# Order of the Vector engine's opening work in the shared token stage: layer-norm moments, first tiles and the first low-half cut

A Trainium2 kernel in raw Bass, reviewed for correctness before it was run.

## The reference

~~~python
import numpy as np
import jax
import jax.numpy as jnp
def _softmax(x, axis=-1):
    return jax.nn.softmax(x, axis=axis)
def _gelu(x):
    return jax.nn.gelu(x, approximate=True)
def _silu(x):
    return jax.nn.silu(x)
def _sigmoid(x):
    return jax.nn.sigmoid(x)
def _layernorm(x, axis=-1, eps=1e-05):
    m = jnp.mean(x, axis=axis, keepdims=True)
    v = jnp.var(x, axis=axis, keepdims=True)
    return (x - m) / jnp.sqrt(v + eps)
def _scatter_add(tgt, idx, src, axis=0):
    return tgt.at[idx].add(src)
def _segment_sum(src, seg, n):
    return jax.ops.segment_sum(src, seg, n)
kernel_name = 'mk_hybrid_d1_jaxref_r8_de7de4'
def setup_inputs(seed: int=0):
    np.random.seed(seed)
    _w = jnp.asarray
    def _L0_attn_a_setup():
        import jax, jax.numpy as jnp
        import numpy as np
        D_MODEL, N_HEADS, LATENT, ROPE = (512, 128, 64, 64)
        HEAD_DIM = D_MODEL // N_HEADS
        B, S = (2, 128)
        key = jax.random.key(seed)
        ks = jax.random.split(key, 9)
        def w(k, i, o):
            return jax.random.normal(k, (i, o), dtype=jnp.float32) * (1.0 / np.sqrt(i))
        return {'x': jax.random.normal(ks[0], (B, S, D_MODEL), dtype=jnp.float32), 'Wq_down': w(ks[1], D_MODEL, LATENT), 'Wq_up': w(ks[2], LATENT, N_HEADS * HEAD_DIM), 'Wq_rope': w(ks[3], D_MODEL, N_HEADS * ROPE), 'Wkv_down': w(ks[4], D_MODEL, LATENT), 'Wk_up': w(ks[5], LATENT, N_HEADS * HEAD_DIM), 'Wv_up': w(ks[6], LATENT, N_HEADS * HEAD_DIM), 'Wk_rope': w(ks[7], D_MODEL, ROPE), 'Wo': w(ks[8], N_HEADS * HEAD_DIM, D_MODEL)}
    _L0_attn_a_in = _L0_attn_a_setup()
    def _L0_attn_b_setup():
        import jax, jax.numpy as jnp
        import numpy as np
        B, S, HID = (2, 256, 512)
        H, P, N, G, K = (128, 64, 128, 8, 4)
        INTER = H * P
        CONV_DIM = INTER + 2 * G * N
        CHUNK = 128
        EPS = 1e-05
        DT_MIN, DT_MAX = (0.0, 100.0)
        def _segsum(a):
            c = a.shape[-1]
            s = jnp.cumsum(a, axis=-1)
            diff = s[..., :, None] - s[..., None, :]
            mask = jnp.tril(jnp.ones((c, c), dtype=bool))
            return jnp.where(mask, diff, -jnp.inf)
        key = jax.random.key(seed)
        ks = jax.random.split(key, 4)
        proj = INTER + CONV_DIM + H
        return {'x': jax.random.normal(ks[0], (B, S, HID), jnp.float32), 'in_proj_w': jax.random.normal(ks[1], (proj, HID), jnp.float32) * 0.02, 'conv_w': jax.random.normal(ks[2], (CONV_DIM, 1, K), jnp.float32) * 0.2, 'conv_b': jnp.zeros((CONV_DIM,), jnp.float32), 'dt_bias': jnp.ones((H,), jnp.float32), 'A_log': jnp.log(jnp.arange(1, H + 1, dtype=jnp.float32)), 'D': jnp.ones((H,), jnp.float32), 'norm_w': jnp.ones((INTER,), jnp.float32), 'out_proj_w': jax.random.normal(ks[3], (HID, INTER), jnp.float32) * 0.02}
    _L0_attn_b_in = _L0_attn_b_setup()
    def _L0_ffn_setup():
        import jax, jax.numpy as jnp
        import numpy as np
        B_, S, D_IN, D_OUT = (4, 256, 512, 512)
        N, RANK, ALPHA = (8, 16, 32)
        SCALE = ALPHA / RANK
        key = jax.random.key(seed)
        kx, ka, kb, kw, kbias = jax.random.split(key, 5)
        x = jax.random.normal(kx, (B_, S, D_IN), dtype=jnp.float32)
        lora_A = jax.random.normal(ka, (N, RANK, D_IN), dtype=jnp.float32) * (1.0 / np.sqrt(D_IN))
        lora_B = jax.random.normal(kb, (N, D_OUT, RANK), dtype=jnp.float32) * (1.0 / np.sqrt(RANK))
        W = jax.random.normal(kw, (D_OUT, D_IN), dtype=jnp.float32) * (1.0 / np.sqrt(D_IN))
        bias = jax.random.normal(kbias, (D_OUT,), dtype=jnp.float32) * 0.01
        lora_weights = jnp.full((N,), 1.0 / N, dtype=jnp.float32)
        return {'x': x, 'lora_A': lora_A, 'lora_B': lora_B, 'W': W, 'bias': bias, 'lora_weights': lora_weights}
    _L0_ffn_in = _L0_ffn_setup()
    _d = {'L0_attn_a_x': _L0_attn_a_in['x'], 'L0_attn_a_Wq_down': _L0_attn_a_in['Wq_down'], 'L0_attn_a_Wq_up': _L0_attn_a_in['Wq_up'], 'L0_attn_a_Wq_rope': _L0_attn_a_in['Wq_rope'], 'L0_attn_a_Wkv_down': _L0_attn_a_in['Wkv_down'], 'L0_attn_a_Wk_up': _L0_attn_a_in['Wk_up'], 'L0_attn_a_Wv_up': _L0_attn_a_in['Wv_up'], 'L0_attn_a_Wk_rope': _L0_attn_a_in['Wk_rope'], 'L0_attn_a_Wo': _L0_attn_a_in['Wo'], 'L0_attn_b_in_proj_w': _L0_attn_b_in['in_proj_w'], 'L0_attn_b_conv_w': _L0_attn_b_in['conv_w'], 'L0_attn_b_conv_b': _L0_attn_b_in['conv_b'], 'L0_attn_b_dt_bias': _L0_attn_b_in['dt_bias'], 'L0_attn_b_A_log': _L0_attn_b_in['A_log'], 'L0_attn_b_D': _L0_attn_b_in['D'], 'L0_attn_b_norm_w': _L0_attn_b_in['norm_w'], 'L0_attn_b_out_proj_w': _L0_attn_b_in['out_proj_w'], 'L0_ffn_lora_A': _L0_ffn_in['lora_A'], 'L0_ffn_lora_B': _L0_ffn_in['lora_B'], 'L0_ffn_W': _L0_ffn_in['W'], 'L0_ffn_bias': _L0_ffn_in['bias'], 'L0_ffn_lora_weights': _L0_ffn_in['lora_weights']}
    _x0 = _d['L0_attn_a_x']
    _d['L0_attn_a_x'] = jax.random.normal(jax.random.fold_in(jax.random.key(seed), 1), (4, 256, 512), dtype=_x0.dtype)
    del _x0
    return _d
def reference(L0_attn_a_x, L0_attn_a_Wq_down, L0_attn_a_Wq_up, L0_attn_a_Wq_rope, L0_attn_a_Wkv_down, L0_attn_a_Wk_up, L0_attn_a_Wv_up, L0_attn_a_Wk_rope, L0_attn_a_Wo, L0_attn_b_in_proj_w, L0_attn_b_conv_w, L0_attn_b_conv_b, L0_attn_b_dt_bias, L0_attn_b_A_log, L0_attn_b_D, L0_attn_b_norm_w, L0_attn_b_out_proj_w, L0_ffn_lora_A, L0_ffn_lora_B, L0_ffn_W, L0_ffn_bias, L0_ffn_lora_weights):
    def _L0_attn_a_ref(x, Wq_down, Wq_up, Wq_rope, Wkv_down, Wk_up, Wv_up, Wk_rope, Wo):
        import jax, jax.numpy as jnp
        import numpy as np
        D_MODEL, N_HEADS, LATENT, ROPE = (512, 128, 64, 64)
        HEAD_DIM = D_MODEL // N_HEADS
        B, S = (2, 128)
        b, s, _ = x.shape
        c_q = x @ Wq_down
        c_kv = x @ Wkv_down
        q_c = (c_q @ Wq_up).reshape(b, s, N_HEADS, HEAD_DIM)
        q_r = (x @ Wq_rope).reshape(b, s, N_HEADS, ROPE)
        k_c = (c_kv @ Wk_up).reshape(b, s, N_HEADS, HEAD_DIM)
        v_c = (c_kv @ Wv_up).reshape(b, s, N_HEADS, HEAD_DIM)
        k_r = x @ Wk_rope
        scale = jnp.asarray((HEAD_DIM + ROPE) ** 0.5, x.dtype)
        scores = (jnp.einsum('bqhd,bkhd->bhqk', q_c, k_c) + jnp.einsum('bqhd,bkd->bhqk', q_r, k_r)) / scale
        attn = jax.nn.softmax(scores, axis=-1)
        out = jnp.einsum('bhqk,bkhd->bqhd', attn, v_c)
        out = out.reshape(b, s, N_HEADS * HEAD_DIM)
        return out @ Wo
    def _L0_attn_b_ref(x, in_proj_w, conv_w, conv_b, dt_bias, A_log, D, norm_w, out_proj_w):
        import jax, jax.numpy as jnp
        import numpy as np
        B, S, HID = (2, 256, 512)
        H, P, N, G, K = (128, 64, 128, 8, 4)
        INTER = H * P
        CONV_DIM = INTER + 2 * G * N
        CHUNK = 128
        EPS = 1e-05
        DT_MIN, DT_MAX = (0.0, 100.0)
        def _segsum(a):
            c = a.shape[-1]
            s = jnp.cumsum(a, axis=-1)
            diff = s[..., :, None] - s[..., None, :]
            mask = jnp.tril(jnp.ones((c, c), dtype=bool))
            return jnp.where(mask, diff, -jnp.inf)
        b, s, _ = x.shape
        proj = jnp.einsum('bsd,ed->bse', x, in_proj_w)
        gate = proj[..., :INTER]
        hBC = proj[..., INTER:INTER + CONV_DIM]
        dt = proj[..., INTER + CONV_DIM:]
        xc = jnp.transpose(hBC, (0, 2, 1))
        xc = jax.lax.conv_general_dilated(xc, conv_w, (1,), [(K - 1, 0)], dimension_numbers=('NCH', 'OIH', 'NCH'), feature_group_count=CONV_DIM)
        xc = xc + conv_b[None, :, None]
        hBC = jax.nn.silu(jnp.transpose(xc, (0, 2, 1)))
        hs = hBC[..., :INTER].reshape(b, s, H, P)
        Bm = hBC[..., INTER:INTER + G * N].reshape(b, s, G, N)
        Cm = hBC[..., INTER + G * N:].reshape(b, s, G, N)
        A = -jnp.exp(A_log)
        dt = jnp.clip(jax.nn.softplus(dt + dt_bias), DT_MIN, DT_MAX)
        rep = H // G
        Bh = jnp.repeat(Bm, rep, axis=2)
        Ch = jnp.repeat(Cm, rep, axis=2)
        nc = s // CHUNK
        xch = (hs * dt[..., None]).reshape(b, nc, CHUNK, H, P)
        Bc = Bh.reshape(b, nc, CHUNK, H, N)
        Cc = Ch.reshape(b, nc, CHUNK, H, N)
        A_dt = (dt * A).reshape(b, nc, CHUNK, H).transpose(0, 3, 1, 2)
        A_cum = jnp.cumsum(A_dt, axis=-1)
        L = jnp.exp(_segsum(A_dt))
        Y_diag = jnp.einsum('bzlhn,bzshn,bhzls,bzshp->bzlhp', Cc, Bc, L, xch)
        decay_states = jnp.exp(A_cum[..., -1:] - A_cum)
        states = jnp.einsum('bzlhn,bhzl,bzlhp->bzhpn', Bc, decay_states, xch)
        states_p = jnp.concatenate([jnp.zeros_like(states[:, :1]), states], axis=1)
        A_last = jnp.pad(A_cum[..., -1], ((0, 0), (0, 0), (1, 0)))
        decay_chunk = jnp.exp(_segsum(A_last))
        new_states = jnp.einsum('bhzc,bchpn->bzhpn', decay_chunk, states_p)
        prev = new_states[:, :-1]
        Y_off = jnp.einsum('bzlhn,bzhpn,bhzl->bzlhp', Cc, prev, jnp.exp(A_cum))
        Y = (Y_diag + Y_off).reshape(b, s, H, P) + hs * D[None, None, :, None]
        y = Y.reshape(b, s, INTER)
        g = y * jax.nn.silu(gate)
        gg = g.reshape(b, s, G, INTER // G)
        var = jnp.mean(gg * gg, axis=-1, keepdims=True)
        gg = gg * jax.lax.rsqrt(var + EPS)
        out = gg.reshape(b, s, INTER) * norm_w
        return jnp.einsum('bsi,oi->bso', out, out_proj_w)
    def _L0_ffn_ref(x, lora_A, lora_B, W, bias, lora_weights):
        import jax, jax.numpy as jnp
        import numpy as np
        B_, S, D_IN, D_OUT = (4, 256, 512, 512)
        N, RANK, ALPHA = (8, 16, 32)
        SCALE = ALPHA / RANK
        h = jnp.einsum('bsd,nrd->nbsr', x, lora_A)
        coef = (SCALE * lora_weights)[:, None, None]
        lora_out = jnp.einsum('nbsr,nor->bso', h, lora_B * coef)
        base = jnp.einsum('bsd,od->bso', x, W) + bias
        return base + lora_out
    x = L0_attn_a_x
    x = x + _L0_attn_a_ref(_layernorm(x, axis=-1), L0_attn_a_Wq_down, L0_attn_a_Wq_up, L0_attn_a_Wq_rope, L0_attn_a_Wkv_down, L0_attn_a_Wk_up, L0_attn_a_Wv_up, L0_attn_a_Wk_rope, L0_attn_a_Wo)
    x = x + _L0_ffn_ref(_layernorm(x, axis=-1), L0_ffn_lora_A, L0_ffn_lora_B, L0_ffn_W, L0_ffn_bias, L0_ffn_lora_weights)
    x = x + _L0_attn_b_ref(_layernorm(x, axis=-1), L0_attn_b_in_proj_w, L0_attn_b_conv_w, L0_attn_b_conv_b, L0_attn_b_dt_bias, L0_attn_b_A_log, L0_attn_b_D, L0_attn_b_norm_w, L0_attn_b_out_proj_w)
    x = x + _L0_ffn_ref(_layernorm(x, axis=-1), L0_ffn_lora_A, L0_ffn_lora_B, L0_ffn_W, L0_ffn_bias, L0_ffn_lora_weights)
    return x
_drawn_inputs = setup_inputs
def setup_inputs(seed=0):
    import zlib
    import numpy as np
    out = dict(_drawn_inputs(seed))
    spreads = {'L0_attn_b_conv_b': (0.0, 0.1),
     'L0_attn_b_dt_bias': (1.0, 0.6),
     'L0_attn_b_D': (1.0, 0.2),
     'L0_attn_b_norm_w': (1.0, 0.2),
     'L0_ffn_lora_weights': (0.125, 0.2)}
    factors = {'L0_attn_b_A_log': 8.0, 'L0_ffn_bias': 6.679}
    for name, (base, spread) in spreads.items():
        noise = np.random.default_rng([zlib.crc32(name.encode()), seed]).standard_normal(out[name].shape)
        drawn = base * np.exp(spread * noise) if base else spread * noise
        out[name] = jnp.asarray(drawn.astype(out[name].dtype))
    for name, factor in factors.items():
        out[name] = (out[name] * factor).astype(out[name].dtype)
    return out
~~~

## The kernel before

This version passed the check below.

Parts that the change does not touch are left out, as marked.

~~~python
import math
from contextlib import ExitStack
import concourse.bass as bass
from concourse import mybir
ds = bass.ds
F32 = mybir.dt.float32
F16 = mybir.dt.float16
BF16 = mybir.dt.bfloat16
ALU = mybir.AluOpType
ACT = mybir.ActivationFunctionType
AX = mybir.AxisListType
P = 128
TOK = 1024
TT = TOK // P
D = 512
DC = D // P
NB = 4
HALF = 512
PAIRS = 64
GROUPS = 8
GP = PAIRS // GROUPS
INTER = 8192
EPS = 1e-5
XS = 256.0
WS = 256.0
QS = 16.0
CREDIT = 3
# ... lines 28 to 33 left out
def build(nc, d, out):
    with ExitStack() as ctx:
        def sb(name, shape, dt=F32, c=ctx):
            return c.enter_context(nc.sbuf_tensor(name, shape, dt))
# ... lines 38 to 46 left out
        m.sem = lambda name: ctx.enter_context(nc.semaphore(name))
# ... lines 48 to 51 left out
        m.bank = [ctx.enter_context(nc.psum_tensor(f"bank{i}", [P, 512], F32)) for i in range(8)]
        weff_kept = nc.dram_tensor("weff_kept", [2, P, DC, D], F16, kind="Internal").ap()
# ... lines 54 to 56 left out
            setup(nc, m, d, weff)
            with ExitStack() as c:
                attention(nc, m, d, c)
            with ExitStack() as c:
                token_stage(nc, m, "ffn1", c, weights=weff, bias=m.bias, weights_to=weff_kept)
        with ExitStack() as c:
            state_space(nc, m, d, c)
        with ExitStack() as c:
            weff = [sb(f"weff_again_{p}", [P, DC, D], F16, c=c) for p in "hl"]
            token_stage(nc, m, "ffn2", c, weights=weff, bias=m.bias, weights_from=weff_kept)
        stored = m.sem("stored")
        with nc.Block() as block:
            @block.sync
            def _(sp):
                sp.dma_start(out.rearrange("b s d -> (b s) d").rearrange("(t p) d -> p t d", p=P),
                             m.x[:, :, :]).then_inc(stored, 16)
                sp.wait_ge(stored, 16)
def setup(nc, m, d, weff_p):
    with ExitStack() as c:
        def sb(name, shape, dt=F32):
            return c.enter_context(nc.sbuf_tensor(name, shape, dt))
        def sem(name):
            return m.sem(name)
        w_raw, weff = sb("w_raw", [P, DC, D]), sb("weff", [P, DC, D])
        lora_a = sb("lora_a", [P, D])
        lora_b = sb("lora_b", [P, DC, P])
        lora_w = sb("lora_w", [P, 1])
        scaled_b = sb("scaled_b", [P, D])
        s_x, s_w, s_la, s_lb, s_lw = (sem(f"set_{n}_landed") for n in ("x", "w", "a", "b", "lw"))
        cleared, ident_ready = sem("ident_cleared"), sem("ident_ready")
        b_turned, b_scaled = sem("lora_b_turned"), sem("lora_b_scaled")
        w_turned, w_copied = sem("w_turned"), sem("w_copied")
        lora_ready, added = sem("lora_ready"), sem("lora_added")
        lw2, weff_hi, weff_lo = sem("lora_w_doubled"), sem("weff_hi"), sem("weff_lo")
        with nc.Block() as block:
            @block.sync
            def _(sp):
                sp.dma_start(w_raw[:, :, :], d["L0_ffn_W"].rearrange("(t p) d -> p t d", p=P)).then_inc(s_w, 16)
                sp.dma_start(lora_a[:, :], d["L0_ffn_lora_A"].rearrange("n r d -> (n r) d")).then_inc(s_la, 16)
                for t in range(DC):
                    sp.dma_start(lora_b[:, t, :].rearrange("p (n r) -> p n r", n=8),
                                 d["L0_ffn_lora_B"][:, t * P:(t + 1) * P, :].rearrange("n p r -> p n r")
                                 ).then_inc(s_lb, 16)
                for n in range(8):
                    sp.dma_start(lora_w[16 * n:16 * n + 16, :],
                                 d["L0_ffn_lora_weights"][n:n + 1].partition_broadcast(16)).then_inc(s_lw, 16)
                sp.dma_start(m.bias[:, :], d["L0_ffn_bias"].partition_broadcast(P)).then_inc(s_x, 16)
                sp.dma_start(m.x[:, :, :], d["L0_attn_a_x"].rearrange("b s d -> (b s) d")
                             .rearrange("(t p) d -> p t d", p=P)).then_inc(s_x, 16)
                for s in m.stage_sems:
                    sp.sem_inc(s, 2)
                sp.wait_ge(s_x, 32)
            @block.gpsimd
            def _(pool):
                nc.gpsimd.memset(m.ident[:, :], 0.0).then_inc(cleared, 1)
                nc.gpsimd.memset(m.identb[:, :], 0.0).then_inc(cleared, 1)
                nc.gpsimd.memset(m.ones[:, :], 1.0)
                nc.gpsimd.memset(m.eps[:, :], EPS)
                pool.wait_ge(cleared, 2)
                for t in (m.ident, m.identb):
                    nc.gpsimd.affine_select(out=t[:, :], in_=t[:, :], compare_op=ALU.not_equal, fill=1.0,
                                            base=0, pattern=[[-1, P]], channel_multiplier=1
                                            ).then_inc(ident_ready, 1)
            @block.tensor
            def _(pe):
                pe.wait_ge(ident_ready, 2)
                pe.wait_ge(s_lb, 16 * DC)
                for t in range(DC):
                    last = nc.tensor.transpose(m.bank[0][:, t * P:(t + 1) * P], lora_b[:, t, :], m.ident[:, :])
                last.then_inc(b_turned, 1)
                pe.wait_ge(s_w, 16)
                for c_ in range(DC):
                    if c_ >= 2:
                        pe.wait_ge(w_copied, c_ - 1)
                    for t in range(DC):
                        last = nc.tensor.transpose(m.bank[1 + c_ % 2][:, t * P:(t + 1) * P],
                                                   w_raw[:, t, c_ * P:(c_ + 1) * P], m.ident[:, :])
                    last.then_inc(w_turned, 1)
                pe.wait_ge(b_scaled, 1)
                pe.wait_ge(s_la, 16)
                for c_ in range(DC):
                    nc.tensor.matmul(m.bank[3 + c_][:, :], lora_a[:, c_ * P:(c_ + 1) * P], scaled_b[:, :],
                                     start=True, stop=True).then_inc(lora_ready, 1)
            @block.scalar
            def _(act):
                for c_ in range(DC):
                    act.wait_ge(w_turned, c_ + 1)
                    nc.scalar.activation(weff[:, c_, :], m.bank[1 + c_ % 2][:, :], ACT.Copy
                                         ).then_inc(w_copied, 1)
                for c_ in range(DC):
                    act.wait_ge(added, c_ + 1)
                    nc.scalar.activation(weff_p[0][:, c_, :], weff[:, c_, :], ACT.Copy, scale=WS).then_inc(weff_hi, 1)
            @block.vector
            def _(dve):
                dve.wait_ge(s_lw, 16 * 8)
                nc.vector.tensor_scalar(lora_w[:, :], lora_w[:, :], 2.0, None, ALU.mult).then_inc(lw2, 1)
                dve.wait_ge(b_turned, 1)
                dve.wait_ge(lw2, 1)
                nc.vector.tensor_scalar(scaled_b[:, :], m.bank[0][:, :], lora_w[:, 0:1], None,
                                        ALU.mult).then_inc(b_scaled, 1)
                for c_ in range(DC):
                    dve.wait_ge(lora_ready, c_ + 1)
                    dve.wait_ge(w_copied, c_ + 1)
                    nc.vector.tensor_tensor(weff[:, c_, :], weff[:, c_, :], m.bank[3 + c_][:, :],
                                            ALU.add).then_inc(added, 1)
                for c_ in range(DC):
                    dve.wait_ge(weff_hi, c_ + 1)
                    nc.vector.scalar_tensor_tensor(weff_p[1][:, c_, :], weff[:, c_, :], WS, weff_p[0][:, c_, :],
                                                   ALU.mult, ALU.subtract).then_inc(weff_lo, 1)
def token_stage(nc, m, name, c, split=False, weights=None, bias=None, heads_out=None,
                weights_to=None, weights_from=None, loads=None):
    def sb(n, shape, dt=F32):
        return c.enter_context(nc.sbuf_tensor(f"{name}_{n}", shape, dt))
    stats = sb("stats", [P, TT, 6])
    moments = sb("moments", [P, TT, 2])
    rstd = sb("rstd", [P, TT])
    recip = sb("recip", [P, 2, P]) if heads_out is not None else None
    tile_n = [sb(f"tile{k}", [P, D]) for k in range(2)]
    parts = isinstance(weights, list)
    if parts:
        tile_p = [[sb(f"turned_{p}{k}", [P, DC, P], F16) for p in "hl"] for k in range(2)]
    else:
        tile_t = [sb(f"turned{k}", [P, DC, P]) for k in range(2)]
    ln = heads_out is None
    batches = ((0, 2), (2, TT))
    (stats_done, moments_done, sd_done, rstd_done, recip_done, normed, turned, hi_done, taken, product, added,
     bias_added) = m.stage_sems
    was = dict(m.stage_counts)
    for s, on, n in ((stats_done, ln, TT), (moments_done, ln, TT), (sd_done, ln, 2), (rstd_done, ln, 2),
                     (recip_done, not ln, TT), (normed, True, TT), (turned, True, TT), (hi_done, split or parts, TT),
                     (taken, True, TT), (product, not split, TT), (added, not split, TT),
                     (bias_added, bias is not None, TT)):
        m.stage_counts[s] += n if on else 0
    with nc.Block() as block:
        @block.sync
        def _(sp):
            if loads is not None:
                loads(sp)
            if weights_to is not None:
                for p in range(2):
                    sp.dma_start(weights_to[p], weights[p][:, :, :]).then_inc(m.weff_moved, 16)
                sp.wait_ge(m.weff_moved, 32)
            if weights_from is not None:
                for p in range(2):
                    sp.dma_start(weights[p][:, :, :], weights_from[p]).then_inc(m.weff_moved, 16)
        @block.vector
        def _(dve):
            def take_moments(tiles):
                for t in tiles:
                    nc.vector.bn_stats(stats[:, t, :], m.x[:, t, :]).then_inc(stats_done, 1)
                for t in tiles:
                    dve.wait_ge(stats_done, was[stats_done] + t + 1)
                    nc.vector.bn_aggr(moments[:, t, :], stats[:, t, :]).then_inc(moments_done, 1)
            def invert(n):
                cols = slice(*batches[n])
                dve.wait_ge(sd_done, was[sd_done] + n + 1)
                nc.vector.reciprocal(rstd[:, cols], rstd[:, cols]).then_inc(rstd_done, 1)
                dve.wait_ge(rstd_done, was[rstd_done] + n + 1)
            def normalise(t, k):
                dve.wait_ge(turned, was[turned] + t - 1)
                if ln:
                    nc.vector.tensor_scalar(tile_n[k][:, :], m.x[:, ds(t, 1), :], moments[:, ds(t, 1), 0],
                                            rstd[:, ds(t, 1)], ALU.subtract, ALU.mult).then_inc(normed, 1)
                else:
                    nc.vector.reciprocal(recip[:, k:k + 1, :], heads_out[:, ds(t, 1), :, 4]
                                         ).then_inc(recip_done, 1)
                    dve.wait_ge(recip_done, was[recip_done] + t + 1)
                    nc.vector.tensor_tensor(
                        tile_n[k][:, :].rearrange("p (h v) -> p h v", v=4),
                        heads_out[:, ds(t, 1), :, 0:4].rearrange("p a h v -> p (a h) v"),
                        recip[:, k, :].unsqueeze(2).to_broadcast([P, P, 4]), ALU.mult).then_inc(normed, 1)
            def cut(t, k):
                if parts:
                    dve.wait_ge(hi_done, was[hi_done] + t + 1)
                    nc.vector.scalar_tensor_tensor(
                        tile_p[k][1][:, :, :].rearrange("p c q -> p (c q)"), m.bank[k][:, :], XS,
                        tile_p[k][0][:, :, :].rearrange("p c q -> p (c q)"), ALU.mult, ALU.subtract
                    ).then_inc(taken, 1)
            def finish(t, k):
                if split:
                    dve.wait_ge(hi_done, was[hi_done] + t + 1)
                    nc.vector.scalar_tensor_tensor(
                        m.xl[:, :, ds(t * P, P)], m.bank[k][:, :].rearrange("p (c q) -> p c q", c=DC), XS,
                        m.xh[:, :, ds(t * P, P)], ALU.mult, ALU.subtract).then_inc(taken, 1)
                else:
                    dve.wait_ge(product, was[product] + t + 1)
                    if bias is not None:
                        dve.wait_ge(bias_added, was[bias_added] + t + 1)
                    if parts:
                        nc.vector.scalar_tensor_tensor(
                            m.x[:, ds(t, 1), :], m.bank[2 + k][:, :].unsqueeze(1), 1 / (XS * WS), m.x[:, ds(t, 1), :],
                            ALU.mult, ALU.add).then_inc(added, 1)
                        return
                    nc.vector.tensor_tensor(m.x[:, ds(t, 1), :], m.x[:, ds(t, 1), :],
                                            m.bank[2 + k][:, :].unsqueeze(1), ALU.add).then_inc(added, 1)
            if ln:
                take_moments(range(2))
                invert(0)
            normalise(0, 0)
            normalise(1, 1)
            if ln:
                take_moments(range(2, TT))
                invert(1)
            cut(0, 0)
            with dve.Fori(0, TT // 2 - 1) as i:
                for k in range(2):
                    normalise(i * 2 + k + 2, k)
                    cut(i * 2 + k + 1, 1 - k)
                    finish(i * 2 + k, k)
            cut(TT - 1, 1)
            finish(TT - 2, 0)
            finish(TT - 1, 1)
        @block.gpsimd
        def _(pool):
            if bias is not None:
                with pool.Fori(0, TT) as t:
                    pool.wait_ge(normed, was[normed] + t + 1)
                    nc.gpsimd.tensor_tensor(m.x[:, ds(t, 1), :], m.x[:, ds(t, 1), :],
                                            bias[:, :].unsqueeze(1), ALU.add).then_inc(bias_added, 1)
        @block.scalar
        def _(act):
            if ln:
                for first, end in batches:
                    act.wait_ge(moments_done, was[moments_done] + end)
                    nc.scalar.activation(rstd[:, first:end], moments[:, first:end, 1], ACT.Sqrt, bias=m.eps[:, 0:1]
                                         ).then_inc(sd_done, 1)
            with act.Fori(0, TT // 2) as i:
                for k in range(2):
                    t = i * 2 + k
                    act.wait_ge(turned, was[turned] + t + 1)
                    if split:
                        nc.scalar.activation(m.xh[:, :, ds(t * P, P)],
                                             m.bank[k][:, :].rearrange("p (c q) -> p c q", c=DC),
                                             ACT.Copy, scale=XS).then_inc(hi_done, 1)
                    else:
                        act.wait_ge(product, was[product] + t - 1)
                        if parts:
                            nc.scalar.activation(tile_p[k][0][:, :, :].rearrange("p c q -> p (c q)"),
                                                 m.bank[k][:, :], ACT.Copy, scale=XS).then_inc(hi_done, 1)
                        else:
                            nc.scalar.activation(tile_t[k][:, :, :].rearrange("p c q -> p (c q)"),
                                                 m.bank[k][:, :], ACT.Copy).then_inc(taken, 1)
        @block.tensor
        def _(pe):
            def turn(t, k):
                pe.wait_ge(normed, was[normed] + t + 1)
                pe.wait_ge(taken, was[taken] + t - 1)
                for c_ in range(DC):
                    last = nc.tensor.transpose(m.bank[k][:, c_ * P:(c_ + 1) * P],
                                               tile_n[k][:, c_ * P:(c_ + 1) * P], m.ident[:, :])
                last.then_inc(turned, 1)
            def multiply(t, k):
                if split:
                    return
                pe.wait_ge(taken, was[taken] + t + 1)
                pe.wait_ge(added, was[added] + t - 1)
                if parts:
                    passes = [ab for c_ in range(DC) for ab in split_passes(
                        tile_p[k][0][:, c_, :], tile_p[k][1][:, c_, :], weights[0][:, c_, :], weights[1][:, c_, :])]
                else:
                    passes = [(tile_t[k][:, c_, :], weights[:, c_, :]) for c_ in range(DC)]
                for i, (x, w) in enumerate(passes):
                    last = nc.tensor.matmul(m.bank[2 + k][:, :], x, w, start=i == 0, stop=i == len(passes) - 1)
                last.then_inc(product, 1)
            turn(0, 0)
            turn(1, 1)
            if weights_from is not None:
                pe.wait_ge(m.weff_moved, 64)
            with pe.Fori(0, TT // 2 - 1) as i:
                for k in range(2):
                    multiply(i * 2 + k, k)
                    turn(i * 2 + k + 2, k)
            multiply(TT - 2, 0)
            multiply(TT - 1, 1)
def attention(nc, m, d, c):
    def sb(n, shape, dt=F32):
        return c.enter_context(nc.sbuf_tensor(n, shape, dt))
    def sem(n):
        return m.sem(n)
    Q_R = QS / (XS * WS)
    QCS = XS
    EXP_SCALE = 1.0 / (QS * QS * (4 + 64) ** 0.5)
    PROB_BIAS = 10 * math.log(2.0)
    key = [[sb(f"key{e}{p}", [P, TOK], F16) for p in "hl"] for e in range(2)]
    vals = sb("vals", [P, TT, P, 10], F16)
    qc_rows = nc.dram_tensor("qc_rows", [3 * D, TOK], F16, kind="Internal").ap()
    wk_rows = nc.dram_tensor("wk_rows", [3 * D, 64], F16, kind="Internal").ap()
    heads_out = sb("heads_out", [P, TT, P, 5])
    wo = sb("wo", [P, DC, D])
    wo_landed = sem("wo_landed")
    rope_raw = [sb(f"rope_raw{k}", [P, DC, P]) for k in range(2)]
    w_rope = d["L0_attn_a_Wq_rope"].rearrange("(c p) n -> p c n", p=P)
    content_k = [sb(f"content_slot{k}", [P, TOK], F16) for k in range(2)]
    wk_k = [sb(f"wk_slot{k}", [P, P], F16) for k in range(2)]
    vals_k = [sb(f"vals_slot{k}", [P, TT, 2, 10], F16) for k in range(2)]
    rope_landed, content_landed = ([sem(f"{n}_landed{k}") for k in range(2)] for n in ("rope", "content"))
    (rope_split, proj_done, q_lo, s_ready, max_done, st_ready, exp_done, ph_done, pl_done, vals_done, vslot_ready,
     ot_out, ot_turned, t_out, heads_added) = counted = [sem("at_" + n) for n in (
         "rope_split", "proj", "q_lo", "s", "max", "st", "exp", "ph", "pl", "vals", "vslot", "ot_out", "ot_turned",
         "t_out", "heads")]
    with ExitStack() as c2:
        def sb2(n, shape, dt=F32):
            return c2.enter_context(nc.sbuf_tensor(n, shape, dt))
        def sem2(n):
            return m.sem(n)
        down = sb2("down_raw", [P, 3, DC, P])
        down_p = [sb2(f"down_{p}", [P, 3, DC, P], F16) for p in "hl"]
        up = sb2("up_raw", [64, 3, D])
        latent_q, latent_kv = sb2("latent_q", [64, TOK]), sb2("latent_kv", [64, TOK])
        qc = [sb2(f"q_content_{p}", [P, DC, TOK], F16) for p in "hl"]
        wk_t = [sb2(f"wk_turned_{p}", [P, DC, 64], F16) for p in "hl"]
        down_landed, up_landed = sem2("down_landed"), sem2("up_landed")
        down_hi, down_lo = sem2("down_hi"), sem2("down_lo")
        wk_ready, wk_hi, wk_lo = sem2("wk_ready"), sem2("wk_hi"), sem2("wk_lo")
        ones_set, rows_stored, v_hi = (sem2(n) for n in ("ones_set", "rows_stored", "v_hi"))
        lat_ready, lat_hi, lat_lo, lat32 = (sem2(f"lat_{n}") for n in ("ready", "hi", "lo", "f32"))
        qc_ready, qc_hi, qc_lo = (sem2(f"qc_{n}") for n in ("ready", "hi", "lo"))
        v_ready, v_taken = sem2("v_ready"), sem2("v_taken")
        def loads(sp):
            pieces = [("Wk_rope", 0, 0), ("Wkv_down", 0, 64), ("Wkv_down", 1, 0), ("Wk_rope", 1, 64),
                      ("Wq_down", 2, 0), ("Wkv_down", 2, 64)]
            for w, s, at in pieces:
                sp.dma_start(down[:, s, :, at:at + 64],
                             d["L0_attn_a_" + w].rearrange("(c p) n -> p c n", p=P)).then_inc(down_landed, 16)
            for i, w in enumerate(("Wq_up", "Wk_up", "Wv_up")):
                sp.dma_start(up[:, i, :], d["L0_attn_a_" + w]).then_inc(up_landed, 16)
            for k in range(2):
                sp.dma_start(rope_raw[k][:, :, :], w_rope[:, :, k * P:(k + 1) * P]).then_inc(rope_landed[k], 16)
        with ExitStack() as c3:
            token_stage(nc, m, "attn_norm", c3, split=True, loads=loads)
        with nc.Block() as block:
            @block.sync
            def _(sp):
                for s in counted:
                    sp.sem_inc(s, CREDIT)
                sp.wait_ge(wk_lo, 1)
                for s, p in enumerate((0, 0, 1)):
                    for g in range(DC):
                        sp.dma_start(wk_rows.rearrange("(g h s v) r -> g s h v r", g=DC, s=3, v=4)[g, s],
                                     wk_t[p][:, g, :]).then_inc(rows_stored, 16)
                sp.wait_ge(qc_lo, 8)
                for s, p in enumerate((0, 1, 0)):
                    for g in range(DC):
                        sp.dma_start(qc_rows.rearrange("(g h s v) t -> g s h v t", g=DC, s=3, v=4)[g, s],
                                     qc[p][:, g, :]).then_inc(rows_stored, 16)
                sp.wait_ge(rows_stored, 16 * 6 * DC)
            @block.gpsimd
            def _(pool):
                nc.gpsimd.memset(vals[:, :, :, :], 0.0).then_inc(ones_set, 1)
                pool.wait_ge(ones_set, 1)
                nc.gpsimd.memset(vals[:, :, :, 4:5], QS).then_inc(ones_set, 1)
                for k in range(2):
                    nc.gpsimd.memset(content_k[k][:, :], 0.0).then_inc(ones_set, 1)
                    nc.gpsimd.memset(wk_k[k][:, :], 0.0).then_inc(ones_set, 1)
            @block.tensor
            def _(pe):
                pe.wait_ge(up_landed, 48)
                for g in range(DC):
                    last = nc.tensor.transpose(m.bank[6][:, g * 64:(g + 1) * 64], up[:, 1, g * P:(g + 1) * P],
                                               m.ident[0:64, 0:64])
                last.then_inc(wk_ready, 1)
                pe.wait_ge(down_lo, 1)
                for s in range(3):
                    for h in range(2):
                        passes = [(a, b) for c_ in range(DC) for a, b in
                                  split_passes(down_p[0][:, s, c_, :], down_p[1][:, s, c_, :],
                                               m.xh[:, c_, h * HALF:(h + 1) * HALF],
                                               m.xl[:, c_, h * HALF:(h + 1) * HALF])]
                        for i, (a, b) in enumerate(passes):
                            last = nc.tensor.matmul(m.bank[2 * s + h][:, :], a, b, start=i == 0,
                                                    stop=i == len(passes) - 1)
                        last.then_inc(lat_ready, 1)
                pe.wait_ge(lat32, 4)
                pe.wait_ge(lat_lo, 4)
                for g in range(DC):
                    for h in range(2):
                        n = 2 * g + h
                        if n >= 4:
                            pe.wait_ge(qc_lo, n - 3)
                        nc.tensor.matmul(m.bank[n % 4][:, :], up[:, 0, g * P:(g + 1) * P],
                                         latent_q[:, h * HALF:(h + 1) * HALF], start=True, stop=True
                                         ).then_inc(qc_ready, 1)
                for t in range(TT):
                    if t >= 2:
                        pe.wait_ge(v_taken, t - 1)
                    nc.tensor.matmul(m.bank[4 + t % 2][:, :], latent_kv[:, t * P:(t + 1) * P], up[:, 2, :],
                                     start=True, stop=True).then_inc(v_ready, 1)
            @block.scalar
            def _(act):
                act.wait_ge(down_landed, 96)
                nc.scalar.activation(down_p[0][:, :, :, :], down[:, :, :, :], ACT.Copy, scale=WS).then_inc(down_hi, 1)
                act.wait_ge(wk_ready, 1)
                nc.scalar.activation(wk_t[0][:, :, :].rearrange("p g r -> p (g r)"), m.bank[6][:, 0:256],
                                     ACT.Copy, scale=WS).then_inc(wk_hi, 1)
                for s in range(2):
                    for h in range(2):
                        act.wait_ge(lat_ready, 2 * s + h + 1)
                        nc.scalar.activation(key[s][0][:, h * HALF:(h + 1) * HALF], m.bank[2 * s + h][:, :],
                                             ACT.Copy, scale=Q_R).then_inc(lat_hi, 1)
                act.wait_ge(lat_ready, 6)
                act.wait_ge(lat_lo, 4)
                for h in range(2):
                    cols = slice(h * HALF, (h + 1) * HALF)
                    nc.scalar.activation(latent_kv[:, cols], m.bank[2 + h][0:64, :], ACT.Copy,
# ... lines 461 to 503 left out
    with ExitStack() as c2:
        def sb2(n, shape, dt=F32):
            return c2.enter_context(nc.sbuf_tensor(n, shape, dt))
# ... lines 507 to 762 left out
def state_space(nc, m, d, c):
    def sb(n, shape, dt=F32):
        return c.enter_context(nc.sbuf_tensor(n, shape, dt))
    def sem(n):
        return m.sem(n)
    OUT_S = 1 / (XS * WS)
    NT = 80
    TAPS, BIAS, SKIP, NORM = slice(0, 4), 4, 5, 6
    DT_, AC_, DEC_ = 0, 16, 32
    chan = sb("chan", [P, NT, 8])
    steps = sb("steps", [P, PAIRS, 40])
    acum_rows = nc.dram_tensor("acum_rows", [PAIRS, 2, TOK], F32, kind="Internal").ap()
    grow_rows = nc.dram_tensor("grow_rows", [PAIRS, 2, HALF], F32, kind="Internal").ap()
    w_in = d["L0_attn_b_in_proj_w"].rearrange("(t p) d -> p t d", p=P)
    w_out = d["L0_attn_b_out_proj_w"].rearrange("(t p) i -> p t i", p=P)
    GATE_T, HS_T, B_T, C_T, DT_T = 0, PAIRS, 2 * PAIRS, 2 * PAIRS + GROUPS, 2 * PAIRS + 2 * GROUPS
# ... lines 779 to 865 left out
    with nc.Block() as block:
# ... lines 867 to 1061 left out
        def _(act):
            def cut(a, tile):
                act.wait_ge(w_turned, tile + 1)
                act.wait_ge(half_ready, tile * 2 - 2 + CREDIT)
# ... lines 1066 to 1100 left out
            def prologue():
                cut(0, 0)
                cut(1, 1)
                for a in range(2):
                    for h in range(2):
                        first_tap(a, a, PAIRS + a * GROUPS, h)
                    cut(a, a + 2)
                    for h in range(2):
                        bc_silu(0, a, h)
                for h in range(2):
                    first_tap(2, 2, 0, h)
                cut(0, 4)
                for h in range(2):
                    silu_pair(0, 0, 0, h)
                for h in range(2):
                    silu_gate(0, 0, 0, h)
                cut(1, 5)
                cb_off_copy(0)
                decays(0, 0)
            def step(g, j, k, first, ahead, beyond):
# ... lines 1121 to 1126 left out
                if beyond:
                    cut(0, tile + 2)
                act.wait_ge(wo_turned, n + 1 + CREDIT)
                if first:
# ... lines 1131 to 1136 left out
                if bc:
# ... lines 1138 to 1141 left out
                    bc_silu(g + 1, 1, 0)
                    cut(1, tile + 3)
                    bc_silu(g + 1, 1, 1)
                else:
# ... lines 1146 to 1149 left out
                    if beyond:
                        cut(1, tile + 3)
                    decays(n + 1, 1 - k)
            def tail(g, more):
                tile = (g + 1) * 18 + 2
                if more:
                    for h in range(2):
                        first_tap(tile, g * 10 + 12, (g + 1) * GP, h)
                    cut(0, tile + 2)
                    for h in range(2):
                        silu_pair(g + 1, 0, 0, h)
# ... lines 1161 to 1165 left out
                if more:
                    silu_gate(g + 1, 0, 0, 1)
                    cut(1, tile + 3)
                for t in range(TT):
                    act.wait_ge(out_scaled, g * TT + t + 1)
# ... lines 1171 to 1179 left out
        def _(dve):
            def cut(a, tile):
                dve.wait_ge(w_hi, tile + 1)
                nc.vector.scalar_tensor_tensor(w_p[a][1][:, :, :].rearrange("p c e -> p (c e)"), b_w[:, :], WS,
# ... lines 1184 to 1247 left out
            def prologue():
                cut(0, 0)
                cut(1, 1)
                for a in range(2):
                    for h in range(2):
                        add_taps(a, PAIRS + a * GROUPS, h)
                    cut(a, a + 2)
                for h in range(2):
                    add_taps(2, 0, h)
                cut(0, 4)
                mask_cb(0, 0)
                mask_cb(0, 1)
                cut(1, 5)
                differences(0, 0)
            def step(g, j, k, first, ahead, beyond):
# ... lines 1263 to 1273 left out
                if beyond:
                    cut(0, tile + 2)
                cut_out(g, j)
                skip(n, k, 0)
# ... lines 1278 to 1285 left out
                if beyond:
                    cut(1, tile + 3)
            def tail(g, more):
                n, tile = g * GP + GP - 1, (g + 1) * 18 + 2
                skip(n, 1, 1)
                add_off(n, 1)
                if more:
                    add_taps(g * 10 + 12, n + 1, 0)
                    add_taps(g * 10 + 12, n + 1, 1)
                    cut(0, tile + 2)
                    mask_cb(g + 1, 0)
                dve.wait_ge(sd_done, g + 1)
                nc.vector.reciprocal(rms[:, :], rms[:, :]).then_inc(rstd_done, 1)
                scale_tile(g, 0)
                if more:
                    mask_cb(g + 1, 1)
                    cut(1, tile + 3)
                split_tile(g, 0)
                for t in range(TT):
# ... lines 1305 to 1387 left out
def time_steps(nc, m, d, sem, chan, steps, acum_rows, grow_rows, w_in, dt_tile, first_loads):
    with ExitStack() as c:
        def sb(n, shape, dt=F32):
            return c.enter_context(nc.sbuf_tensor("ts_" + n, shape, dt))
# ... lines 1392 to 1531 left out
_INS = ['L0_attn_a_x', 'L0_attn_a_Wq_down', 'L0_attn_a_Wq_up', 'L0_attn_a_Wq_rope', 'L0_attn_a_Wkv_down',
# ... lines 1533 to 1536 left out
def kernel(**inputs):
# ... lines 1538 to 1542 left out
    for name in _INS:
        a = _np.ascontiguousarray(inputs[name])
        arrays[f"in_{name}_dram"] = a
        handles[name] = nc.dram_tensor(f"in_{name}_dram", a.shape, mybir.dt.from_np(a.dtype),
                                       kind="ExternalInput").ap()
    out = nc.dram_tensor("out_dram", (4, 256, 512), F32, kind="ExternalOutput").ap()
# ... lines 1549 to 1552 left out
~~~

## The change

The token stage normalises eight token tiles, transposes them on the PE and, when the weights come as fp16 high and low parts, cuts each transposed tile into a high half (ScalarE) and a low half (VectorE) before the matmul passes. The change issues the Vector engine's cut of tile 0 directly after the first two tiles are normalised, ahead of the moments for the other six tiles. The first product can then start earlier, and the remaining `bn_stats`/`bn_aggr` work runs while the PE multiplies.

~~~diff
--- before.py
+++ after.py
@@ -253,12 +253,12 @@
                 take_moments(range(2))
                 invert(0)
             normalise(0, 0)
             normalise(1, 1)
+            cut(0, 0)
             if ln:
                 take_moments(range(2, TT))
                 invert(1)
-            cut(0, 0)
             with dve.Fori(0, TT // 2 - 1) as i:
                 for k in range(2):
                     normalise(i * 2 + k + 2, k)
                     cut(i * 2 + k + 1, 1 - k)
~~~

## The check

The check is the build for the chip, then a run in the instruction-level simulator with its race detector on. The run must end, and the outputs must be finite and agree with the reference within bounds. The ways it can end:

A. it passes
B. a data race: two accesses to the same memory (SBUF, PSUM or DRAM) that nothing orders, a PSUM bank conflict among them
C. a semaphore race: a wait that different increments can meet, or an increment or clear that is not ordered with a wait and can change what the wait sees
D. deadlock or hang: instructions wait on each other for ever, whether the build finds the cycle, the simulator stops, or the run times out
E. NaN or inf turns up in an output or on the way
F. wrong values: finite, but they differ from the reference by more than the check allows
G. a read of memory that was never written or still holds another tile's data, or an access out of bounds
H. the build refuses the kernel: no space, an operand or instruction that the hardware rules do not allow, or a check of the builder such as low-precision accumulation
I. the chip stops the program with an error

## The review, before the run

**What moves.** Only `cut(0, 0)` moves on the Vector queue, to before `take_moments(range(2, TT))` and `invert(1)`. No operand, buffer or increment changes. The risk is therefore a wait reached before the work that leads to it.

**Which stages are affected.** `cut` does something only `if parts`.
- `attn_norm` passes no weights, so `parts` is False and the move has no effect.
- A stage with `heads_out` has `ln` False, so nothing lies between the old and new places.
- `ffn2` passes a Python list `[sb(...) for p in "hl"]` and keeps `heads_out=None`, so both `parts` and `ln` are True. `ffn1` takes `weff`, which is indexed `weights[p]` and `weff_p[0]`. Its definition is not shown, but it is evidently the same kind of list.

**The cut's wait (least trusted).** `cut(0, 0)` begins with `dve.wait_ge(hi_done, was[hi_done] + t + 1)`, which is `was + 1`. With `parts` set, only ScalarE raises `hi_done`, inside its `act.Fori(0, TT // 2)` loop. Before that loop, ScalarE runs straight through:

`for first, end in batches: act.wait_ge(moments_done, was[moments_done] + end)`

With `batches = ((0, 2), (2, TT))` the two waits are `was + 2` and `was + 8`. ScalarE's queue is in order, so it cannot reach its first high-half activation until `moments_done` is at `was + 8`.

**Counts in the new order.**
- VectorE: `take_moments(range(2))` leaves `moments_done` at `was + 2`. `invert(0)` gets `sd_done` at `was + 1` from ScalarE's first Sqrt. `normalise(0, 0)` and `normalise(1, 1)` wait for `turned` at `was - 1` and `was`, which are already met. `cut(0, 0)` then waits for `hi_done` at `was + 1`.
- ScalarE: after the first Sqrt it waits for `moments_done` at `was + 8`. The value is `was + 2`, and the missing six increments come from `take_moments(range(2, TT))`, now behind the cut.
- PE: `turn(0, 0)` and `turn(1, 1)` complete, then `multiply(0, 0)` waits for `taken` at `was + 1`, which the blocked cut would raise.
- GpSimd: it adds the bias for two tiles and waits for `normed` at `was + 3`.

VectorE waits on ScalarE and ScalarE waits on VectorE. No other engine raises either semaphore.

**Could the credit rescue it?** `sp.sem_inc(s, 2)` adds 2 to every stage semaphore once. The waits for buffer reuse, such as `was[turned] + t - 1`, are right only if `was` already contains that 2. If it did not, `moments_done` would still be two above its count at most, making `was + 4` against `was + 8`. ScalarE would stay blocked either way.

**Old order.** All eight moments came before the cut, so ScalarE's second wait was met by VectorE alone. `invert(1)` then waited only on the second Sqrt. That is why the earlier version ran.

**Checked and safe.**
- Bank 0: PE writes it in `turn(0, 0)`. ScalarE reads it after `turned`, VectorE after `hi_done`, and PE rewrites it only after `taken`. The move keeps this order.
- `tile_p[0][1]`: written by the cut and read by PE after `taken`; unchanged.
- `stats`, `moments`, `rstd`: columns 2 to 7 are written and read in the same relative order as before.
- GpSimd's bias add on `m.x` tile t follows `normed` for t. The later moments read tiles 2 to 7, which are not yet touched.
- Increments per stage are unchanged, so `m.stage_counts` stays right.
- Numerics, shapes and dtypes are as before. No new race, uninitialised read or space demand appears.

**First failure.** `attn_norm` and the attention work before `ffn1` run as before. The run stops in `ffn1`, after two tiles are normalised and transposed.

Chances: A 2%, B 1%, C 1%, D 94%, E 0.5%, F 0.5%, G 0.5%, H 0.5%, I 0%.

Forecast: D.

## The result

The version deadlocked.

~~~text
DeadlockException: Deadlock detected!
simulate(): machine quiescent with 18 timeline(s) still parked — deadlock:
  core 0 I-10441: parked on SemWait { wait: SyncWait { sync_type: semaphore, id: 106, ant_name: Some("stage_normed"), wait_mode: sem_ge_reg, wait_value: None, wait_reg: Some("Pool_tmp_3417") }, receive_overhead_ns: 8 }
  core 0 I-3295: parked on SemWait { wait: SyncWait { sync_type: semaphore, id: 108, ant_name: Some("stage_hi"), wait_mode: sem_ge_imm, wait_value: Some(11), wait_reg: None }, receive_overhead_ns: 7 }
  core 0 I-3296: parked on DeviceAcquire { device: Engine { engine: DVE, component: WAIT_STAGE }, role: OTHER, parts: DeviceParts { mask: 65535, mode: 0 } }
  core 0 I-3297: parked on DeviceAcquire { device: Engine { engine: DVE, component: WAIT_STAGE }, role: OTHER, parts: DeviceParts { mask: 65535, mode: 0 } }
  core 0 I-3298: parked on DeviceAcquire { device: Engine { engine: DVE, component: WAIT_STAGE }, role: OTHER, parts: DeviceParts { mask: 65535, mode: 0 } }
  core 0 I-3299: parked on DeviceAcquire { device: Engine { engine: DVE, component: WAIT_STAGE }, role: OTHER, parts: DeviceParts { mask: 65535, mode: 0 } }
  core 0 I-3300: parked on DeviceAcquire { device: Engine { engine: DVE, component: WAIT_STAGE }, role: OTHER, parts: DeviceParts { mask: 65535, mode: 0 } }
  core 0 I-3301: parked on DeviceAcquire { device: Engine { engine: DVE, component: WAIT_STAGE }, role: OTHER, parts: DeviceParts { mask: 65535, mode: 0 } }
  core 0 I-3303: parked on DeviceAcquire { device: Engine { engine: DVE, component: WAIT_STAGE }, role: OTHER, parts: DeviceParts { mask: 65535, mode: 0 } }
  core 0 I-3305: parked on DeviceAcquire { device: Engine { engine: DVE, component: WAIT_STAGE }, role: OTHER, parts: DeviceParts { mask: 65535, mode: 0 } }
  core 0 I-3313: parked on DeviceAcquire { device: Engine { engine: DVE, component: ISSUE_QUEUE }, role: OTHER, parts: DeviceParts { mask: 65535, mode: 0 } }
  core 0 I-3434: parked on SemWait { wait: SyncWait { sync_type: semaphore, id: 102, ant_name: Some("stage_moments"), wait_mode: sem_ge_imm, wait_value: Some(18), wait_reg: None }, receive_overhead_ns: 8 }
  core 0 I-3436: parked on DeviceAcquire { device: Engine { engine: Activation, component: WAIT_STAGE }, role: OTHER, parts: DeviceParts { mask: 65535, mode: 0 } }
  core 0 I-3483: parked on SemWait { wait: SyncWait { sync_type: semaphore, id: 109, ant_name: Some("stage_taken"), wait_mode: sem_ge_reg, wait_value: None, wait_reg: Some("PE_tmp_3479") }, receive_overhead_ns: 1
~~~

## The repair

A later version passed the same check. Against the failing version:

~~~diff
--- before.py
+++ after.py
@@ -248,21 +248,22 @@
                             ALU.mult, ALU.add).then_inc(added, 1)
                         return
                     nc.vector.tensor_tensor(m.x[:, ds(t, 1), :], m.x[:, ds(t, 1), :],
                                             m.bank[2 + k][:, :].unsqueeze(1), ALU.add).then_inc(added, 1)
             if ln:
                 take_moments(range(2))
                 invert(0)
             normalise(0, 0)
             normalise(1, 1)
+            if ln:
+                take_moments(range(2, TT))
             cut(0, 0)
             if ln:
-                take_moments(range(2, TT))
                 invert(1)
             with dve.Fori(0, TT // 2 - 1) as i:
                 for k in range(2):
                     normalise(i * 2 + k + 2, k)
                     cut(i * 2 + k + 1, 1 - k)
                     finish(i * 2 + k, k)
             cut(TT - 1, 1)
             finish(TT - 2, 0)
             finish(TT - 1, 1)
~~~

## Why

**The fault.** The change moved `cut(0, 0)` ahead of this block on the Vector queue:

`if ln:` holding `take_moments(range(2, TT))` and `invert(1)`.

In a stage with `parts` set, the cut starts with `dve.wait_ge(hi_done, was[hi_done] + t + 1)`. The only raiser of `hi_done` in that stage is ScalarE's high-half activation, inside `act.Fori(0, TT // 2)`. That loop follows the two Sqrt activations in ScalarE's code. The second Sqrt waits on `act.wait_ge(moments_done, was[moments_done] + end)` with `end` equal to `TT`, which is 8.

**Code order.**
- VectorE: moments of tiles 0 and 1, `invert(0)`, `normalise(0, 0)`, `normalise(1, 1)`, the wait on `hi_done`, then moments of tiles 2 to 7.
- ScalarE: first Sqrt, the wait for all eight moments, second Sqrt, then the loop that raises `hi_done`.

VectorE's wait stands before the moments ScalarE needs. ScalarE's wait stands before the activation VectorE needs. Neither can advance.

**The numbers.** The message has VectorE waiting for `stage_hi` at 11 and ScalarE waiting for `stage_moments` at 18. Each fits a `was` of 10: a base of 2, which matches `sp.sem_inc(s, 2)`, plus 8 from `attn_norm`. That stage counts `moments_done` because `ln` is true, and `hi_done` because `split` is true. So 10 + 0 + 1 = 11, and 10 + 8 = 18. With two moments taken, `moments_done` has only 12; the other six increments lie behind the parked cut. The starting value of `m.stage_counts` is in lines left out, but both printed values agree on 2. They also place the stop in `ffn1`, since by the same count, with the 8 of `ssm_norm` in between, ScalarE's second wait in `ffn2` would ask for a `stage_moments` of 34.

**The other parked entries.** The DVE entries on `WAIT_STAGE` and `ISSUE_QUEUE`, and the Activation entry on `WAIT_STAGE`, fit instructions held up behind the two waits.

PE waits on `stage_taken` through a register. The first such wait in its `Fori` is in `multiply`, trip 0, k = 0. It needs the increment that the parked cut would give.

The Pool entry waits on `stage_normed`. Only two tiles are normalised, so it fits the bias loop at t = 2. The register values for PE and Pool are not printed. These two engines are victims and not part of the cycle.

**The repair.** It puts `take_moments(range(2, TT))` back before `cut(0, 0)`. VectorE then raises `moments_done` to 18 without needing anything from ScalarE's loop. ScalarE passes its second wait, issues the second Sqrt, enters the loop and raises `hi_done` to 11. The cycle is gone. This is a cure: no wait was dropped or weakened, and that version passed the same check.

`invert(1)` stays behind the cut. That is safe because ScalarE's second Sqrt waits only for the moments and precedes the first high-half activation. `invert(1)` also still precedes `normalise` of tile 2, the first reader of the inverted second batch of `rstd`. The split of the `if ln:` block in two is only the form this takes.

**Not settled.** No timing is shown, so the evidence does not say whether placing the cut before `invert(1)` gains anything. Four of the 18 parked timelines are not printed.

## On a chip

The chip would most likely hang too: the Trainium skill's page "PSUM — Partial Sum Buffer" says the ScalarE and VectorE queues are strict FIFO, and its page "Debugging Trainium Hangs" names unsatisfiable semaphore waits as a cause of kernel hangs. Both waits and their order are in the code, so this is not an objection of the checker alone; no chip run is shown.

## The review in hindsight

The forecast was right in letter, cause and place. The deciding step was to read ScalarE's code before its loop and see that the second of `batches` asks for `was + 8`: "it cannot reach its first high-half activation until `moments_done` is at `was + 8`". Setting that beside the two moments VectorE has issued by then gave the cycle.

The review also tested whether the credit of 2 could hide the gap, but it looked at `moments_done` alone. With the credit outside `was`, `hi_done` would stand at `was + 2`, and the cut's wait for `was + 1` would pass at once, before the high half exists; VectorE would then go on to the other moments. So that branch of the argument was wrong, though it did not apply. The printed waits, 11 and 18, both give a `was` of 10, so the credit is already inside it.

It inferred that `ffn1`'s weights are a list, since the definition is left out. The parked `stage_hi` wait at 11, together with `stage_moments` at 18, confirms that. The predicted waits of PE on `taken` and GpSimd on `normed` also appear in the message.

## What to carry to other kernels

When a wait is moved earlier on one engine's queue, list the increments that this engine would have made between the new place and the old one. Then follow the awaited semaphore to its raiser and read every wait in front of that raiser in its own queue. If any of them needs one of the delayed increments, and no starting credit or other raiser can meet either wait, the two engines stop for ever. Pay most heed to batched waits such as "all eight tiles", since they tie a raiser to work far beyond the tile at hand.
